# A change to a kernel

A Trainium2 kernel in raw Bass. Each change is traced through the code before it is run; then its result is given, and at the end why.

## The inputs

The reference program's inputs, by name, type and shape:

~~~text
x: float32 [4096, 128]
adj: float32 [4096, 4096]
L0_gnn_h0: float32 [4096, 128]
L0_gnn_a: float32 [256, 1]
L0_gnn_temp: float32 [5]
L0_ffn_gamma: float32 [128]
L0_ffn_beta: float32 [128]
L0_ffn_Wr: float32 [128, 8]
L0_ffn_br: float32 [8]
L0_ffn_W1: float32 [8, 128, 256]
L0_ffn_b1: float32 [8, 256]
L0_ffn_W2: float32 [8, 256, 128]
L0_ffn_b2: float32 [8, 128]
~~~

## The kernel

This version passes the check below. Parts that the changes do not touch are left out, as marked.

~~~python
from contextlib import ExitStack
import concourse.bass as bass
from concourse import mybir
P = 128
N = 4096
F = 128
T = N // P
SB = 4
W = SB * P
S = T // SB
CH = 4
JB = 2 * CH
B = T // JB
E = 8
# ... lines 15 to 25 left out
CAP = 2 * W
NT = (2 * CAP + E * (P - 1)) // P
ROWS = E * CAP + 2 * W
RT = 6
# ... lines 30 to 41 left out
def program(nc, x, adj, h0, a, temp, gamma, beta, Wr, br, W1, b1, W2, b2, out):
    with ExitStack() as ctx:
        def sb(name, shape, dt=F32):
            return ctx.enter_context(nc.sbuf_tensor(name, shape, dt))
        def sem(name):
            return ctx.enter_context(nc.semaphore(name))
# ... lines 48 to 54 left out
        y_dram = [nc.dram_tensor(f"y_dram{k}", (NT * P, F), F32, kind="Internal").ap() for k in range(PH)]
        w_dram = nc.dram_tensor("w_dram", (E, P, 2 * H), F32, kind="Internal").ap()
        edges = sb("edges", [P, T * N], U8)
        stage = sb("stage", [P, 4096])
        nat = sb("nat", [P, 2048])
        thr = sb("thr", [P, 2, W])
        v = sb("v", [P, 2, T, 2 * F], F16)
        sq = sb("sq", [P, T, 2, 6], BF16)
        ring = sb("ring", [P, 2, 4, W], BF16)
        t1 = sb("t1", [P, SB, 2 * F])
        xs = sb("xs", [P, SB, F])
        colmean = sb("colmean", [P, F])
        featsum = sb("featsum", [P, F])
        identb = sb("identb", [P, P], BF16)
        ident = sb("ident", [P, P])
        mean = sb("mean", [P, T])
        rstd = sb("rstd", [P, T])
        kpow = sb("kpow", [P, 2, T])
        mant = sb("mant", [P, 2, T])
        wts = sb("wts", [P, T, 4])
        cc = sb("cc", [P, T, 3])
        rs = sb("rs", [P, T])
        coe = sb("coe", [P, 12])
        f2 = sb("f2", [P, T])
        meancol = sb("meancol", [P, 1])
        loc = sb("loc", [P, 16, SB])
        small = sb("small", [P, 6, 8])
        acol = sb("acol", [P, 2])
# ... lines 83 to 98 left out
        hT1 = sb("hT1", [P, HH * W])
        hT = [nat[:, 0:1024].rearrange("p (k w) -> p k w", k=HH),
              hT1[:].rearrange("p (k w) -> p k w", k=HH)]
        w1s = [part.rearrange("p k (e h) -> p (k e) h", h=H) for part in hT]
        z = sb("z", [P, 2, W], F16)
        bound = sb("bound", [P, 8])
        signs = hT1[:].bitcast(U8).rearrange("p (c k h w r) -> p c r h k w", c=2, k=CH, h=2, r=2)
        twins = hT1[:].bitcast(BF16).rearrange("p (c w) -> p c w", c=2)
        level = z[:].rearrange("p k w -> p (k w)").bitcast(U8).rearrange("p (k q w) -> p k q w", k=2, q=2)
        level32 = z[:].rearrange("p k w -> p (k w)").bitcast(U32).rearrange("p (k q i) -> p k q i", k=2, q=2)
        codes8 = edges[:].bitcast(I8)
        codes32 = edges[:].bitcast(U32).rearrange("p (j s i) -> p j s i", j=T, s=S)
        scr = sb("scr", [P, SB * F])
        spare = edges[:].bitcast(F32).rearrange("p (j s i) -> p j s i", j=T, s=S)
        spare16 = edges[:].bitcast(F16).rearrange("p (j s i) -> p j s i", j=T, s=S)
        x2 = [spare[:, 0:SB, s, :] for s in range(S)]
        zrows = [spare16[:, SB:2 * SB, s, :] for s in range(ROUTED)]
        wtile = [spare[:, 8 + 2 * n:10 + 2 * n, 0:2, :] for n in range(RT)]
        w1t = [spare16[:, 8 + 2 * n, 0:2, :] for n in range(RT)]
        w2t = [spare[:, 9 + 2 * n, 0:2, :] for n in range(RT)]
        ztile = [spare16[:, 20 + n, 1, :] for n in range(RT)]
        ytile = [spare[:, 20 + n, 0, :] for n in range(RT)]
        zcol = [spare16[:, 26 + n, 0, :] for n in range(2)]
        htile = [spare[:, 28 + n, 0:2, :] for n in range(2)]
        back = [spare[:, 8:24, 2 + k, :] for k in range(PH)]
# ... lines 124 to 130 stand in the diff
        hots = zflat[:, 0:128].rearrange("p (h k t e) -> p h k t e", h=2, k=2, t=SB)
        hot = [hots[:, s % 2] for s in range(ROUTED)] + [scr0[:, 0:64].rearrange("p (k t e) -> p k t e", k=2, t=SB)] * 2
        moved = zflat[:, 128:256].rearrange("p (g e) -> p g e", e=E)
        slotf = zflat[:, 256:272].rearrange("p (h k t) -> p h k t", h=2, k=2)
        shift = zflat[:, 272:280]
        moves = zflat[:, 280:296]
        place = scr0[:, 64:96].rearrange("p (t e) -> p t e", e=E)
        both = scr0[:, 96:112].bitcast(BF16).rearrange("p (t e) -> p t e", e=E)
        before = scr0[:, 112:128].bitcast(BF16).rearrange("p (t e) -> p t e", e=E)
        chosen = scr1[:, 0:64].rearrange("p (k t e) -> p k t e", k=2, t=SB)
        total = scr1[:, 64:68].bitcast(BF16)
        first = scr1[:, 72:80]
        multiples = scr1[:, 80:88]
        count = scr1[:, 96:104]
        ahead = scr[:, 0:8 * NT].rearrange("p (n e) -> p n e", e=E)
        picked = scr[:, 8 * NT:16 * NT].rearrange("p (n e) -> p n e", e=E)
        upto = scr[:, 368:432].rearrange("p (e m) -> p e m", e=E)
        grid = scr[:, 432:496].rearrange("p (e m) -> p e m", e=E)
        tiles, ends = scr[:, 496:504], scr[:, 504:512]
        owner, begin = scr[:, 432:432 + NT], scr[:, 456:456 + NT]
        wflat = wts[:].rearrange("p t c -> p (t c)")
        slots = wflat[:, 0:8 * ROUTED].bitcast(U32).rearrange("p (s k t) -> p s k t", s=ROUTED, k=2)
        gate = wflat[:, 48:48 + 8 * ROUTED].rearrange("p (s k t) -> p s k t", s=ROUTED, k=2)
        expert = wflat[:, 96:96 + NT]
        parts = [scr[:].bitcast(F16).rearrange("p (t d) -> p t d", t=SB), t1[:].bitcast(F16)[:, :, 2 * F:4 * F]]
        below = t1[:, 2, F:F + P // 2].bitcast(BF16)
# ... lines 157 to 171 stand in the diff
        iota = sb("iota", [P, E])
        dead = sq[:].rearrange("p t g c -> p (t g c)").bitcast(F32)
        lg, top = [dead[:, n * 32:n * 32 + 32].rearrange("p (t e) -> p t e", e=E) for n in range(2)]
        tix = dead[:, 64:96].bitcast(U32).rearrange("p (t e) -> p t e", e=E)
        wfb = identb[:].bitcast(F32).rearrange("p (k t e) -> p k t e", k=2, t=SB)
        wf = [wfb] * (S - 1) + [spare[:, 8, 5, 0:64].rearrange("p (k t e) -> p k t e", k=2, t=SB)]
        wT = thr[0:E, 1, :]
        bank = [ctx.enter_context(nc.psum_tensor(f"bank{i}", [P, 512], F32)) for i in range(8)]
        sqb, tp = [bank[4], bank[5]], [bank[6], bank[7]]
        turned32 = [b[:].bitcast(U32).rearrange("p (k i) -> p k i", k=CH) for b in tp]
        acc1 = [[bank[2 * side + t // 2][:, t % 2 * 2 * F:(t % 2 + 1) * 2 * F] for t in range(SB)] for side in range(2)]
        fb = [bank[4]] * (S - 1) + [bank[0]]
        zturned = bank[5][:].bitcast(F16)[:, 0:2 * F]
        hb = [bank[5], bank[6]]
        yb = [bank[4], bank[7]]
        x_in = [sem(f"x_in{g}") for g in range(XG)]
        a_in, w_in = sem("a_in"), sem("w_in")
        const_done = sem("const_done")
        adj_in = [sem(f"adj_in{n}") for n in range(SLOTS)]
        ln_done, sq_done = sem("ln_done"), sem("sq_done")
        norm_done = [sem("norm_dve"), sem("norm_act")]
# ... lines 193 to 232 left out
        ty_done, ty_ready, sums_added, routed_out = (
            sem("ty_done"), sem("ty_ready"), sem("sums_added"), sem("routed_out"))
# ... lines 235 to 246 left out
        def row(ap, n):
            return ap.rearrange("(o n) -> o n", o=1).to_broadcast([P, n])
# ... lines 249 to 255 left out
        for k in range(PH):
            for r in range(NT + 2):
                unit = (2 * k + 3) * 2 * PAIRS + (2 * (r + LATE[k]) + 1 if k < PH - 1 else r + 2 * LATE[k])
                ROUNDS[unit] = (k, r)
        ALLT = PH * NT
# ... lines 261 to 264 left out
        def _(sp):
# ... lines 266 to 275 left out
            def thresholds(s):
                sp.dma_start(thr[:, 0, :].rearrange("p (t d) -> p t d", d=P),
                             thr_dram[ds(s * SB, SB), :].unsqueeze(0).to_broadcast([P, SB, P])
# ... lines 279 to 297 left out
            def clear(n):
# ... lines 299 to 302 left out
                zeros = scr[:].bitcast(F16)
                sp.dma_start(part[:, rows], zeros.unsqueeze(1).to_broadcast(list(part[:, rows].shape))
# ... lines 305 to 351 left out
            def load_tile(k, i):
                n = k * NT + i
                if n >= RT:
                    sp.wait_ge(ty_done, n - RT + 1)
                first_row = sp.value_load(itab[k][0:1, 1, i:i + 1])
                sp.dma_start(ztile[n % RT], z_dram[k % 2][ds(first_row, P), :]).then_inc(tile_in[n % RT], 16)
                owns = sp.value_load(itab[k][0:1, 0, i:i + 1])
                sp.dma_start(wtile[n % RT], w_dram[ds(owns, 1)].rearrange("o p (j c w) -> (o p) j c w", j=2, c=2)
                             ).then_inc(tile_in[n % RT], 16)
            for k in range(PH):
                sp.wait_ge(tables_ready, k + 1)
                sp.wait_ge(z_out[k], 16 * 4 * SB)
                for i in range(NT):
                    load_tile(k, i)
            for s in range(ROUTED, S):
                sp.wait_ge(dense_ready, s - ROUTED + 1)
                sp.dma_start(out_v[:, s * SB:(s + 1) * SB, :], x2[s]).then_inc(dense_out, 16)
            sp.wait_ge(dense_out, 32)
        raw = loc[:, 2:6].rearrange("p k t -> p (k t)")
        factors = raw.rearrange("p (t g) -> p t g", g=4)
        @block.gpsimd
        def _(pool):
# ... lines 374 to 379 stand in the diff
            nc.gpsimd.affine_select(out=identb[:], in_=identb[:], compare_op=ALU.not_equal, fill=1.0,
                                    base=0, pattern=[[-1, P]], channel_multiplier=1)
            nc.gpsimd.affine_select(out=ident[:], in_=ident[:], compare_op=ALU.not_equal, fill=1.0,
# ... lines 383 to 389 stand in the diff
            with nc.allow_non_contiguous_dma(reason="8 KiB of biases, once"):
                pool.dma_start(bcol[:], b1.rearrange("e (k h) -> h e k", h=P)).then_inc(w_in, 16)
            pool.wait_ge(max_ready, 1)
            nc.gpsimd.partition_all_reduce(gmax[:, 1:2], gmax[:, 0:1], P,
                                           bass.bass_isa.ReduceOp.max).then_inc(max_done, 1)
            pool.wait_ge(parts_ready, 1)
            for t in range(1, T, 2):
                hi, lo = v[:, 1, t, 0:F], v[:, 1, t, F:2 * F]
                nc.gpsimd.tensor_scalar(hi, xn[:, t], mant[:, 1, t:t + 1], None, ALU.mult)
                nc.gpsimd.tensor_scalar(quarter, xn[:, t], mant[:, 1, t:t + 1], None, ALU.mult)
                pool.drain()
                nc.gpsimd.tensor_tensor(lo, quarter, hi, ALU.subtract)
                pool.drain().then_inc(quarter_done, 1)
            nc.gpsimd.tensor_copy(wts[:, :, 0], pf[:, 10])
            nc.gpsimd.tensor_copy(wts[:, :, 2], pf[:, 11])
            nc.gpsimd.tensor_tensor(wts[:, :, 1], pf[:, 10], pf[:, 10], ALU.mult)
            nc.gpsimd.tensor_tensor(wts[:, :, 3], pf[:, 11], pf[:, 11], ALU.mult)
            pool.drain()
            def softmax_sums(s):
                sl = ds(s * SB, SB)
                nc.gpsimd.tensor_tensor(factors, factors, wts[:, sl, :], ALU.mult)
                pool.drain()
                nc.gpsimd.tensor_tensor(factors[:, :, 0:2], factors[:, :, 0:2], factors[:, :, 2:4], ALU.add)
                pool.drain()
                nc.gpsimd.tensor_scalar(loc[:, 6], factors[:, :, 0], 0.0, None, ALU.is_equal)
# ... lines 415 to 453 left out
                for t in range(SB):
                    if s + t == 0:
                        nc.gpsimd.tensor_copy(featsum[:], xs[:, t, :])
                    else:
                        nc.gpsimd.tensor_tensor(featsum[:], featsum[:], xs[:, t, :], ALU.add)
                    if t < SB - 1:
                        pool.drain()
                pool.drain().then_inc(features_added, 1)
            finish_rows(0)
            for s in range(2, S):
                if s > 2:
                    pool.wait_ge(parts_out, (s - 2) * 32)
                high_parts(s - 2, parts[1], 0)
                finish_rows(s - 1)
                add_features(s - 2)
            add_features(S - 2)
            finish_rows(S - 1)
            pool.wait_ge(ring_free, (S * PAIRS - CP) * 2 + RING)
            high_parts(S - 2, v[:, 1], (S - 2) * SB)
            pool.wait_ge(parts_out, (S - 2) * 32)
            nc.gpsimd.memset(scr[:], 0.0)
# ... lines 475 to 481 stand in the diff
                                    base=0, pattern=[[1, P]], channel_multiplier=-1)
            pool.drain().then_inc(route_const, 1)
            pool.wait_ge(ring_free, S * PAIRS * 2 + RING)
            high_parts(S - 1, v[:, 1], (S - 1) * SB)
            add_features(S - 1)
            pool.wait_ge(bounds_done, 1)
            nc.gpsimd.partition_all_reduce(bound[:, 2:4], bound[:, 0:2], P,
                                           bass.bass_isa.ReduceOp.max).then_inc(bounds_done, 1)
            def rows2(s):
                pool.dma_start(xs[:], x_v[:, ds(s * SB, SB), :]).then_inc(x2_in, 16)
                pool.dma_start(h0s, h0_v[:, ds(s * SB, SB), :]).then_inc(x2_in, 16)
                pool.dma_start(ft, feat_v[:, ds(s * SB, SB), :]).then_inc(x2_in, 16)
            def scatter_rows(s):
                pool.wait_ge(zrows_ready, s + 1)
                pool.wait_ge(slots_ready, s + 1)
                if s == 0:
                    pool.wait_ge(zero_out, ZEROS * 16)
                if s == 4:
                    pool.wait_ge(zt_done, NT)
                for k in range(2):
                    for t in range(SB):
# ... lines 503 to 506 left out
            def gather_rows(k):
                pool.wait_ge(y_slots, k + 1)
                for n in range(RT):
                    pool.wait_ge(y_out[n], 16 * len([g for g in range((k + 1) * NT) if g % RT == n]))
                for slot in range(2):
                    for t in range(2 * SB):
                        nc.gpsimd.indirect_dma_start(
# ... lines 514 to 516 left out
                            bounds_check=NT * P - 1).then_inc(gathered[k], 16)
# ... lines 518 to 528 left out
            nc.gpsimd.tensor_scalar(first, iota[:], float(CAP), None, ALU.mult)
            nc.gpsimd.tensor_scalar(multiples, iota[:], float(P), None, ALU.mult)
# ... lines 531 to 547 left out
        def _(act):
            act.wait_ge(temp_in, 16)
            nc.scalar.activation(coe[:, 5:10], coe[:, 0:5], ACT.Exp, scale=-1.0).then_inc(temp_exp, 1)
            def copy_columns(g):
                act.wait_ge(x_turned, g + 1)
                nc.scalar.activation(xnt[:, g * W:(g + 1) * W], bank[g % 7][:], ACT.Copy).then_inc(copied, 1)
# ... lines 554 to 583 left out
            def evacuate(s, t, side):
                nc.scalar.activation(t1[:, t, 0:F], acc1[side][t][:, 0:F], ACT.Copy,
# ... lines 586 to 591 left out
            def evacuate2(s):
# ... lines 593 to 595 left out
                for t in range(SB):
                    nc.scalar.activation(t1[:, t, 0:F], acc1[s % 2][t][:, 0:F], ACT.Copy,
# ... lines 598 to 633 left out
            nc.scalar.activation(thrT, bank[3][0:T, 0:P], ACT.Copy).then_inc(f1_copied, 1)
# ... lines 635 to 648 left out
            def gelu_tile(k, i):
                n = k * NT + i
# ... lines 651 to 653 left out
                if n >= 2:
                    act.wait_ge(ty_done, n - 1)
                for c in range(HH):
                    nc.scalar.activation(htile[n % 2][:, c, :], bank[6][:, c * P:(c + 1) * P], ACT.Gelu,
                                         bias=btab[k][:, i, c:c + 1], scale=bound[:, 6:7]).then_inc(th_ready, 1)
            def tile_round(unit):
                if unit in ROUNDS:
# ... lines 661 to 663 left out
                    if 0 <= r - 1 < NT:
# ... lines 665 to 667 left out
                    if r == NT + 1:
                        store_tile(k, NT - 1)
            def result_tile(k, i):
                n = k * NT + i
                act.wait_ge(ty_done, n + 1)
                if n >= RT:
                    act.wait_ge(y_out[n % RT], n // RT * 16)
                nc.scalar.activation(ytile[n % RT], bank[7][:, 0:F], ACT.Copy).then_inc(ty_ready, 1)
            def store_tile(k, i):
                n = k * NT + i
# ... lines 678 to 733 left out
        def _(dve):
# ... lines 735 to 744 left out
            for k in range(XG):
# ... lines 746 to 761 left out
                for t in range(2 * k * SB, (2 * k + 1) * SB):
                    ins = nc.vector.tensor_scalar(xn[:, t], xn[:, t], mean[:, t:t + 1], rstd[:, t:t + 1],
                                                  ALU.subtract, ALU.mult)
# ... lines 765 to 774 left out
            nc.vector.tensor_copy(pf[:, 1:3].rearrange("p k t -> p t k"),
                                  bank[7][:, 0:2 * T].rearrange("p (t k) -> p t k", k=2))
# ... lines 777 to 781 left out
            nc.vector.tensor_scalar(pf[:, 4], pf[:, 2], gmax[:, 1:2], None, ALU.subtract)
# ... lines 783 to 790 left out
            nc.vector.tensor_tensor(pf[:, 6], pf[:, 6], pf[:, 12], ALU.subtract)
            nc.vector.tensor_tensor(pf[:, 7], pf[:, 7], pf[:, 12], ALU.subtract)
# ... lines 793 to 804 left out
            nc.vector.tensor_copy(colmean[:], bank[7][:, P:P + F]).then_inc(colmean_in, 1)
# ... lines 806 to 811 left out
            for c in range(3):
# ... lines 813 to 815 left out
                if c < 2:
                    for k, src in enumerate((pf[:, 15:17], pf[:, 17:19])):
                        nc.vector.tensor_tensor(src, src, sqv[:, :, :, k, c], ALU.subtract)
                    dve.drain()
            dve.drain().then_inc(squares_ready, 1)
            def low_parts(src, jt, made, own, others):
# ... lines 822 to 826 left out
                for t, g in others + own:
                    if own and (t, g) == own[0]:
                        dve.drain()
                    ins = nc.vector.scalar_tensor_tensor(lo[:, g, jt + t], src[:, jt + t],
                                                         mant[:, g, jt + t:jt + t + 1],
                                                         hi[:, g, jt + t], ALU.mult, ALU.subtract)
# ... lines 833 to 852 left out
            def negative_masks(s, jt, pair, p, coded=False, units=(0, 1)):
                if not coded:
                    dve.wait_ge(code_done, pair + 1)
                for q in units:
                    dve.wait_ge(ring_free, pair * 2 + (q + 1))
                    nc.vector.tensor_scalar(by_tile(ring[:, 1, (2 * p + q) % 4, :]),
                                            by_pair(codes8[:, ds((jt + q) * N + s * W, W)]), float(NEG),
                                            kpow[:, 1, jt + q:jt + q + 1], ALU.is_equal, ALU.mult
# ... lines 861 to 865 left out
            def combine(s, t, side):
                dve.wait_ge(evac_done, s * SB + (t // 2 + 1) * 2)
                nc.vector.scalar_tensor_tensor(t1[:, t, 0:F], acc1[side][t][:, F:2 * F], cc[:, s * SB + t, 1:2],
                                               t1[:, t, 0:F], ALU.mult, ALU.add).then_inc(acc_free, 1)
# ... lines 870 to 875 left out
            def add_neighbours():
                nc.vector.tensor_tensor(xs[:], xs[:], t1[:, :, 0:F], ALU.add)
                dve.drain()
            def clamp():
                nc.vector.tensor_scalar(t1[:, :, 0:F], xs[:], -THRESH, THRESH, ALU.max, ALU.min)
                dve.drain()
            def shrink():
                nc.vector.tensor_tensor(xs[:], xs[:], t1[:, :, 0:F], ALU.subtract).then_inc(feat_ready, 1)
            def combine2(s):
                for t in range(SB):
                    dve.wait_ge(evac_done, (s + S) * SB + (t // 2 + 1) * 2)
                    nc.vector.scalar_tensor_tensor(t1[:, t, 0:F], acc1[s % 2][t][:, F:2 * F], cc[:, s * SB + t, 1:2],
                                                   t1[:, t, 0:F], ALU.mult, ALU.add).then_inc(acc_free, 1)
                dve.drain()
            def rest_parts(s, out, tile, g, ts, last):
                for t in ts:
                    dve.wait_ge(part_hi[g], s * SB + t + 1)
                    ins = nc.vector.scalar_tensor_tensor(out[g][:, tile + t, F:2 * F], xs[:, t, :],
                                                         mant[:, g, s * SB + t:s * SB + t + 1],
                                                         out[g][:, tile + t, 0:F], ALU.mult, ALU.subtract)
# ... lines 896 to 910 left out
                        levels(pair + 2)
                    if not s:
                        continue
                    if p == 1:
                        read_squares(s - 1)
                    if p == 2:
                        invert_sums(s - 1)
                    if s > 1 and 2 <= p < 6:
                        rest_parts(s - 2, parts, 0, (1, 1, 0, 0)[p - 2], (0, 1) if p % 2 == 0 else (2, 3), p == 5)
                    if 7 <= p < 7 + SB:
                        combine(s - 1, p - 7, (s - 1) % 2)
                    if p == 12:
                        add_mean(s - 1)
                    if p == 13:
                        add_neighbours()
                    if p == 14:
                        clamp()
                    if p == 15:
                        shrink()
            levels(0)
            codes(0)
# ... lines 932 to 944 stand in the diff
                nc.vector.tensor_tensor(loc[:, 0, 0:2], loc[:, 0, 0:2], loc[:, 1, 0:2], ALU.max)
                dve.drain()
                nc.vector.tensor_tensor(bound[:, 0:1], loc[:, 0, 0:1], loc[:, 0, 1:2], ALU.max)
# ... lines 948 to 954 stand in the diff
                nc.vector.tensor_scalar(wrs[:], wrs[:], gb[:, 0:1], None, ALU.mult)
                for k in range(2):
                    nc.vector.tensor_scalar(w1s[k], w1s[k], gb[:, 0:1], None, ALU.mult)
                dve.drain()
            def scales():
                dve.wait_ge(bounds_done, 2)
                nc.vector.tensor_scalar(bound[:, 2:4], bound[:, 2:4], 1e-18, None, ALU.max)
                dve.drain()
                nc.vector.tensor_scalar(bound[:, 4:6].bitcast(U32), bound[:, 2:4].bitcast(U32), 0x7F800000, None,
                                        ALU.bitwise_and)
                dve.drain()
                nc.vector.tensor_scalar(bound[:, 4:6], bound[:, 4:6], 2.0 ** -13, None, ALU.mult)
                dve.drain()
                nc.vector.reciprocal(bound[:, 2:4], bound[:, 4:6])
                nc.vector.tensor_tensor(bound[:, 6:7], bound[:, 4:5], bound[:, 5:6], ALU.mult)
                dve.drain().then_inc(weights_scaled, 1)
            def split_weights(q):
                src = w1s[q // 2][:, q % 2 * 2:q % 2 * 2 + 2]
                hi, lo = w1[:, 0, 2 * q:2 * q + 2], w1[:, 1, 2 * q:2 * q + 2]
                dve.wait_ge(w1_high, q + 1)
                nc.vector.scalar_tensor_tensor(lo, src, bound[:, 2:3], hi, ALU.mult,
                                               ALU.subtract).then_inc(w1_split, 1)
            def split_columns(s):
                dve.drain()
                if s == S - 1:
                    dve.wait_ge(h_done, E * HH)
                nc.vector.tensor_scalar(z[:, 0], xnT, bound[:, 3:4], None, ALU.mult)
                dve.drain()
                nc.vector.scalar_tensor_tensor(z[:, 1], xnT, bound[:, 3:4], z[:, 0], ALU.mult,
                                               ALU.subtract).then_inc(z_ready, 1)
            def split_rows(s):
                rows = t1[:, :, 0:F]
                nc.vector.tensor_scalar(zrows[s][:, :, 0:F], rows, bound[:, 3:4], None, ALU.mult)
                dve.drain()
                nc.vector.scalar_tensor_tensor(zrows[s][:, :, F:2 * F], rows, bound[:, 3:4], zrows[s][:, :, 0:F],
                                               ALU.mult, ALU.subtract).then_inc(zrows_ready, 1)
            def route_constants():
# ... lines 992 to 1006 stand in the diff
                dve.drain()
                nc.vector.tensor_scalar(rs[:], own[:], coe[:, 8:9], coe[:, 1:2], ALU.mult, ALU.add)
                dve.drain()
                nc.vector.tensor_tensor(cc[:], cc[:], rs[:].unsqueeze(2).to_broadcast([P, T, 3]), ALU.mult)
                dve.drain().then_inc(factors2_ready, 1)
            def layer_origin(s):
                dve.wait_ge(x2_in, s * 48 + 48)
                nc.vector.scalar_tensor_tensor(xs[:], h0s, coe[:, 11:12], xs[:], ALU.mult, ALU.add)
                dve.drain()
            def layer_features(s):
                for t in range(SB):
                    nc.vector.scalar_tensor_tensor(x2[s][:, t, :], ft[:, t, :], own[:, s * SB + t:s * SB + t + 1],
                                                   xs[:, t, :], ALU.mult, ALU.add)
                dve.drain().then_inc(x_used, 1)
            def attended(s):
                for t in range(SB):
                    nc.vector.scalar_tensor_tensor(t1[:, t, 0:F], colmean[:], cc[:, s * SB + t, 2:3],
                                                   t1[:, t, 0:F], ALU.mult, ALU.add)
                dve.drain()
            def add_rows(s):
                nc.vector.tensor_tensor(x2[s], x2[s], t1[:, :, 0:F], ALU.add)
# ... lines 1028 to 1038 left out
            def norm_rows(s):
# ... lines 1040 to 1042 left out
                for t in range(SB):
                    ins = nc.vector.tensor_scalar(t1[:, t, 0:F], x2[s][:, t, :], loc[:, 9, t:t + 1],
                                            loc[:, 12, t:t + 1], ALU.subtract, ALU.mult)
                ins.then_inc(xn2_ready, 1)
            def norm_columns(s):
                dve.wait_ge(xT_done, s + 1)
                nc.vector.tensor_copy(xnT, fb[s][:]).then_inc(xT_ready, 1)
            def two_largest(s):
                dve.wait_ge(lg_done, s + 1)
                nc.vector.tensor_tensor(lg, fb[s][:, 0:SB * E].rearrange("p (t e) -> p t e", e=E),
                                        brb[:].unsqueeze(1).to_broadcast([P, SB, E]), ALU.add)
# ... lines 1054 to 1059 left out
                nc.vector.tensor_tensor(small[:, 0, 0:SB], top[:, :, 1], top[:, :, 0], ALU.subtract).then_inc(gap_ready, 1)
# ... lines 1061 to 1063 left out
                for k in range(2):
                    nc.vector.tensor_tensor(hot[s][:, k], iota[:].unsqueeze(1).to_broadcast([P, SB, E]),
                                            top[:, :, 2 + k:3 + k].to_broadcast([P, SB, E]), ALU.is_equal)
# ... lines 1067 to 1078 left out
            def expert_weights(s):
# ... lines 1080 to 1085 left out
                else:
                    for k in range(2):
                        nc.vector.tensor_tensor(wf[s][:, k], hot[s][:, k],
                                                loc[:, 14 + k].unsqueeze(2).to_broadcast([P, SB, E]), ALU.mult)
                    dve.drain()
                    nc.vector.tensor_tensor(wf[s][:, 0], wf[s][:, 0], wf[s][:, 1], ALU.add).then_inc(wf_ready, 1)
            def token_slots(s):
                dve.wait_ge(rank_done, s + 1)
                nc.vector.tensor_tensor(place, fb[s][:, 0:SB * E].rearrange("p (t e) -> p t e", e=E),
                                        first.unsqueeze(1).to_broadcast([P, SB, E]), ALU.add)
                if s % 2:
                    nc.vector.tensor_copy(count, fb[s][:, SB * E:SB * E + E])
# ... lines 1098 to 1104 left out
            def over_tiles(ap):
                return ap.unsqueeze(1).to_broadcast([P, NT, E])
            def over_experts(ap):
                return ap.unsqueeze(2).to_broadcast([P, NT, E])
            def tile_counts():
                nc.vector.tensor_tensor(grid, count.unsqueeze(2).to_broadcast([P, E, E]),
                                        multiples.unsqueeze(1).to_broadcast([P, E, E]), ALU.is_gt)
                dve.drain()
                nc.vector.tensor_reduce(tiles, grid, X, ALU.add)
                dve.drain()
                nc.vector.tensor_tensor(grid, upto, tiles.unsqueeze(1).to_broadcast([P, E, E]), ALU.mult)
                dve.drain()
                nc.vector.tensor_reduce(ends, grid, X, ALU.add)
                dve.drain()
                nc.vector.tensor_tensor(ahead, over_tiles(ends), over_experts(steps), ALU.is_le)
                dve.drain()
            def tile_tables(k):
                nc.vector.tensor_reduce(owner, ahead, X, ALU.add)
                nc.vector.tensor_tensor(picked, ahead, over_tiles(tiles), ALU.mult)
                dve.drain()
                nc.vector.tensor_reduce(begin, picked, X, ALU.add)
                nc.vector.tensor_scalar(expert, owner, float(E - 1), None, ALU.min)
                dve.drain()
                nc.vector.tensor_tensor(begin, steps, begin, ALU.subtract)
                nc.vector.tensor_copy(itab[k][:, 0], expert)
                nc.vector.tensor_scalar(owner, owner, float(CAP), None, ALU.mult)
                dve.drain()
# ... lines 1132 to 1138 stand in the diff
                dve.drain()
                for c in range(HH):
                    nc.vector.tensor_tensor(picked, ahead, over_tiles(bcol[:, :, c]), ALU.mult)
                    dve.drain()
                    ins = nc.vector.tensor_reduce(btab[k][:, :, c], picked, X, ALU.add)
                    dve.drain()
                ins.then_inc(biases_ready, 1)
            def result_slots(k):
                nc.vector.tensor_tensor(shift, ends, tiles, ALU.subtract)
                dve.drain()
                nc.vector.scalar_tensor_tensor(shift, shift, float(P), first, ALU.mult, ALU.subtract)
                dve.drain()
                nc.vector.tensor_tensor(moved, zflat[:, 0:128].rearrange("p (g e) -> p g e", e=E),
                                        shift.unsqueeze(1).to_broadcast([P, 16, E]), ALU.mult)
                dve.drain()
                nc.vector.tensor_reduce(moves, moved, X, ALU.add)
                dve.drain()
                nc.vector.tensor_tensor(moves, moves, zflat[:, 256:272], ALU.add)
                dve.drain()
                nc.vector.tensor_copy(ytab[k].rearrange("p h k t -> p (h k t)"), moves).then_inc(y_slots, 1)
            def expert_biases(s):
                dve.wait_ge(wT_done, s - ROUTED + 1)
                nc.vector.tensor_copy(wT, fb[s][0:E, :]).then_inc(wT_ready, 1)
            def add_biases(s):
                dve.wait_ge(b2_done, s - ROUTED + 1)
                nc.vector.tensor_tensor(x2[s], x2[s], fb[s][:].rearrange("p (t d) -> p t d", d=F),
# ... lines 1165 to 1179 left out
            def turned_tile(k, i):
                n = k * NT + i
# ... lines 1182 to 1185 left out
            def tile_round(unit):
                if unit in ROUNDS:
                    k, r = ROUNDS[unit]
                    if r < NT:
# ... lines 1190 to 1231 left out
            for s in range(1, S):
                f = s - 1
                for p in range(PAIRS):
# ... lines 1235 to 1237 left out
                    if p == 1 and f == 0:
                        dve.wait_ge(mean_done, 1)
                        nc.vector.tensor_copy(colmean[:], bank[7][:, 0:F])
# ... lines 1241 to 1318 left out
        def _(pe):
# ... lines 1320 to 1322 left out
            def first_products(g):
                pe.wait_ge(copied, g + 1)
                for t in range(g * SB, (g + 1) * SB):
                    mm = nc.tensor.matmul(bank[7][:, 2 * t:2 * t + 2], xnt[:, t * P:(t + 1) * P], acol[:],
                                          start=True, stop=True)
                if g == NG - 1:
                    mm.then_inc(f_done, 1)
            for g in range(NG):
# ... lines 1331 to 1333 left out
                for t in range(SB):
                    tr = nc.tensor.transpose(bank[g % 7][:, t * P:(t + 1) * P], xn[:, g * SB + t], ident[:])
# ... lines 1336 to 1341 left out
            def sums(acc, jt, pair, p, ready=None, squares=None, units=(0, 1)):
                for q in units:
# ... lines 1344 to 1346 left out
                    for t in range(SB):
                        if lead:
                            pe.wait_ge(acc_free, ready[t])
                        for g in range(2):
                            lhs = ring[:, g, (2 * p + q) % 4, t * P:(t + 1) * P]
                            for k in range(2):
                                mm = nc.tensor.matmul(acc[t][:, g * F:(g + 1) * F], lhs,
# ... lines 1354 to 1356 left out
                            if squares is not None:
                                o = (t * 2 + g) * 6
                                mm = nc.tensor.matmul(squares[:, o:o + 6], lhs, sq[:, jt + q, g, :],
                                                      start=lead and g == 0 and t == 0, stop=False,
                                                      skip_group_check=True)
                    mm.then_inc(ring_free, 1)
# ... lines 1363 to 1384 left out
            nc.tensor.transpose(bank[3][0:T, 0:P], pf[:, 3], ident[:]).then_inc(f1_turned, 1)
            pe.wait_ge(diag_ready, 1)
            nc.tensor.matmul(bank[7][:, P:P + F], meancol[:].to_broadcast([P, P]), diag,
# ... lines 1388 to 1394 left out
            def rows_to_columns(s):
# ... lines 1396 to 1398 left out
                for t in range(SB):
                    tr = nc.tensor.transpose(fb[s][:, t * P:(t + 1) * P], t1[:, t, 0:F], ident[:])
                tr.then_inc(xT_done, 1)
            def logits(s):
                pe.wait_ge(xT_ready, s + 1)
                for t in range(SB):
                    mm = nc.tensor.matmul(fb[s][:, t * E:(t + 1) * E], xnT[:, t * P:(t + 1) * P], wrs[:],
                                          start=True, stop=True)
                mm.then_inc(lg_done, 1)
            def ranks(s):
                pe.wait_ge(hot_ready, s + 1)
                if s == 0:
                    pe.wait_ge(route_const, 1)
                nc.tensor.matmul(fb[s][:, 0:SB * E], below, both.rearrange("p t e -> p (t e)"), start=True, stop=False)
                mm = nc.tensor.matmul(fb[s][:, 0:SB * E], ones, before.rearrange("p t e -> p (t e)"),
                                      start=False, stop=True)
                if s % 2:
                    mm = nc.tensor.matmul(fb[s][:, SB * E:SB * E + E], ones, total, start=True, stop=True)
                mm.then_inc(rank_done, 1)
            def weights_to_columns(s):
                pe.wait_ge(wf_ready, s - ROUTED + 1)
                for t in range(SB):
                    tr = nc.tensor.transpose(fb[s][0:E, t * P:(t + 1) * P], wf[s][:, 0, t, :], ident[:])
                tr.then_inc(wT_done, 1)
# ... lines 1423 to 1429 stand in the diff
                n = k * NT + i
                pe.wait_ge(tile_in[n % RT], (n // RT + 1) * 32)
                if n:
                    pe.wait_ge(zt_ready, n)
                for c in range(2):
                    tr = nc.tensor.transpose(zturned[:, c * F:(c + 1) * F], ztile[n % RT][:, c * F:(c + 1) * F], identh)
                tr.then_inc(zt_done, 1)
            def hidden_tile(k, i):
                n = k * NT + i
                pe.wait_ge(zt_ready, n + 1)
                if n:
                    pe.wait_ge(th_ready, n * HH)
                for c in range(HH):
                    for a, b in ((0, 0), (0, 1), (1, 0)):
                        mm = nc.tensor.matmul(bank[6][:, c * P:(c + 1) * P], w1t[n % RT][:, a, c * P:(c + 1) * P],
                                              zcol[n % 2][:, b * F:(b + 1) * F], start=(a + b == 0), stop=(a == 1))
                mm.then_inc(th_done, 1)
            def rows_tile(k, i):
                n = k * NT + i
                pe.wait_ge(th_ready, n * HH + HH)
                if i == 0:
                    pe.wait_ge(tables_ready, k + 1)
                if n:
                    pe.wait_ge(ty_ready, n)
# ... lines 1454 to 1463 stand in the diff
                    if r < NT:
                        turn_tile(k, r)
                    if 0 <= r - 1 < NT:
                        hidden_tile(k, r - 1)
                    if 0 <= r - 2:
                        rows_tile(k, r - 2)
            def hidden(d, e):
                n = d * E + e
                for k in range(HH):
                    if n == 0:
                        pe.wait_ge(w1_split, E // 2)
                        pe.wait_ge(weights_in, 16)
                        pe.wait_ge(zt_ready, ALLT)
                        pe.wait_ge(th_ready, ALLT * HH)
                    if e == 0 and k == 0:
                        pe.wait_ge(z_ready, d + 1)
                    if n:
                        pe.wait_ge(h_ready, n * HH + k - 1)
                    for i, j in ((0, 0), (0, 1), (1, 0)):
                        mm = nc.tensor.matmul(hb[k][:], w1[:, i, e, k * P:(k + 1) * P], z[:, j],
                                              start=(i + j == 0), stop=(i == 1))
                    mm.then_inc(h_done, 1)
            def expert_rows(d, e):
                n = d * E + e
                pe.wait_ge(h_ready, n * HH + 2)
                if n == 0:
                    pe.wait_ge(ty_ready, ALLT)
                if n == 1:
                    pe.wait_ge(b2_added, 1)
                if n >= 2:
                    pe.wait_ge(y_added, n - 1)
                for t in range(SB):
                    for k in range(HH):
                        mm = nc.tensor.matmul(yb[(e + 1) % 2][:, t * F:(t + 1) * F],
# ... lines 1498 to 1504 stand in the diff
                if p >= PAIRS - 2 * CP:
                    pe.wait_ge(parts_done, p // CP + 1)
                sums(acc1[0], 2 * p, S * PAIRS + p, p, first_ready(S) if p == 0 else None)
                if p == 4:
                    pe.wait_ge(w1_in, 32)
                    for e in range(E):
                        for k in range(HH):
                            nc.tensor.matmul(bank[5][:, e * HH + k:e * HH + k + 1],
                                             w1s[e // 4][:, e % 4, k * P:(k + 1) * P], gb[:, 1:2], start=True, stop=True)
                    nc.tensor.matmul(bank[5][:, E * HH:E * HH + E], gb[:, 1:2].to_broadcast([P, P]), wrs[:],
                                     start=True, stop=True).then_inc(folded, 1)
                if p == PAIRS - 1:
                    pe.wait_ge(features_added, S)
                    nc.tensor.matmul(bank[7][:, 0:F], meancol[:].to_broadcast([P, P]), featsum[:],
                                     start=True, stop=True).then_inc(mean_done, 1)
            for s in range(1, S):
                f = s - 1
                for p in range(PAIRS):
                    for q in range(2):
                        sums(acc1[s % 2], 2 * p, (s + S) * PAIRS + p, p,
                             first_ready(S + s) if p == 0 else None, units=(q,))
                        tile_round((s * PAIRS + p) * 2 + q)
# ... lines 1527 to 1571 left out
~~~

## The check

Each version is built for the chip and then run in the instruction-level simulator with its race detector on. The run must end, and the outputs must be finite and agree with the reference within bounds. A version can fail by a data race, a semaphore race, a deadlock, NaN or inf, wrong values, a read of memory that it has not written, or a refusal by the build. The simulator fills memory that was never written with NaN and refuses most reads of bytes that still belong to an earlier tile. The race detector takes semaphore waits and drains, with what follows from them, as order. Queue order serves between TensorE's matmuls and transposes, except in the row-tile case below; on another engine it does not order a compute instruction's write after an earlier compute instruction's read, whatever the distance. It also counts as data races, when nothing orders them, two engines on one PSUM bank and 32-partition quadrant, reads included; two matmuls from different row tiles of one tiling mode into one bank and quadrant; and two Pool instructions in which different Q7 cores both read or both write the same 16 partitions, the cores being counted from each operand's start partition. A wait on an engine's compute instruction covers its earlier compute instructions. Most reads of SBUF or PSUM bytes last written under another tensor's name are refused, padding included.

## Change 1, to the kernel above

~~~diff
--- before.py
+++ after.py
@@ -124,7 +124,7 @@
         tab = [spare[:, 30, 1, :], spare[:, 31, 1, :], spare[:, 30, 2, :]]
         itab = [b[:, 0:2 * NT].bitcast(I32).rearrange("p (k n) -> p k n", k=2) for b in tab]
         ytab = [b[:, 96:112].bitcast(U32).rearrange("p (h k t) -> p h k t", h=2, k=2) for b in tab]
-        owned = [b[0:E, 112:124].bitcast(BF16) for b in tab]
+        owned = [b[0:96, 112:124].bitcast(BF16) for b in tab]
         btab = [b[:, 2 * NT:4 * NT].rearrange("p (n k) -> p n k", k=HH) for b in tab]
         scr0, scr1 = spare[:, 30, 0, :], spare[:, 31, 0, :]
         zflat = z[:].rearrange("p k w -> p (k w)").bitcast(F32)
@@ -157,15 +157,16 @@
         ones = t1[:, 2, F + P // 2:2 * F].bitcast(BF16)
         steps = t1[:, 3, F:F + NT]
         here = t1[:, 3, F + 24:F + 25]
-        b2p = [t1[0:E, 0, F:F + 64].bitcast(BF16), t1[0:E, 0, F + 64:2 * F].bitcast(BF16), t1[0:E, 1, F:F + 64].bitcast(BF16)]
-        b2rest = scr[0:E, 8 * NT:8 * NT + F]
+        b2p = t1[0:96, 0, F:F + 64].bitcast(BF16)
+        b2rest = scr[0:96, 8 * NT:8 * NT + F]
+        b2part = t1[0:96, 0, F + 64:2 * F].bitcast(BF16)
         identh = t1[:, 3, F + 32:F + 96].bitcast(F16)
         ft = nat[:, 1024:1536].rearrange("p (t d) -> p t d", d=F)
         h0s = nat[:, 1536:2048].rearrange("p (t d) -> p t d", d=F)
         xnT = thr[:, 0, :]
         wrs = sb("wrs", [P, E])
         own = f2
-        b2s = sb("b2s", [E, F])
+        b2s = sb("b2s", [96, F])
         bcol = sb("bcol", [P, E, HH])
         gb = sb("gb", [P, 2])
         brb = sb("brb", [P, E])
@@ -374,6 +375,7 @@
             nc.gpsimd.memset(identb[:], 0.0)
             nc.gpsimd.memset(ident[:], 0.0)
             nc.gpsimd.memset(meancol[:], 1.0 / N)
+            nc.gpsimd.memset(b2s[:], 0.0)
             nc.gpsimd.iota(iota[:], [[1, E]], base=0, channel_multiplier=0,
                            allow_small_or_imprecise_dtypes=True)
             pool.drain()
@@ -383,7 +385,8 @@
                                     base=0, pattern=[[-1, P]], channel_multiplier=1)
             pool.drain().then_inc(const_done, 1)
             pool.dma_start(wrs[:], Wr).then_inc(w_in, 16)
-            pool.dma_start(b2s[:], b2).then_inc(w_in, 16)
+            for c in range(3):
+                pool.dma_start(b2s[32 * c:32 * c + E], b2).then_inc(w_in, 16)
             pool.dma_start(gb[:, 0:1], gamma.rearrange("(d o) -> d o", o=1)).then_inc(w_in, 16)
             pool.dma_start(gb[:, 1:2], beta.rearrange("(d o) -> d o", o=1)).then_inc(w_in, 16)
             pool.dma_start(brb[:], row(br, E)).then_inc(w_in, 16)
@@ -475,7 +478,11 @@
             nc.gpsimd.memset(ones, 1.0)
             nc.gpsimd.memset(below, 1.0)
             nc.gpsimd.iota(steps, [[1, NT]], base=0, channel_multiplier=0, allow_small_or_imprecise_dtypes=True)
-            nc.gpsimd.iota(here, [[1, 1]], base=0, channel_multiplier=1, allow_small_or_imprecise_dtypes=True)
+            for c in range(3):
+                pool.drain()
+                nc.gpsimd.iota(here[32 * c:32 * c + 32], [[1, 1]], base=0, channel_multiplier=1,
+                               allow_small_or_imprecise_dtypes=True)
+            pool.drain()
             nc.gpsimd.tensor_copy(identh, ident[:])
             pool.drain()
             nc.gpsimd.affine_select(out=below, in_=below, compare_op=ALU.is_gt, fill=0.0,
@@ -932,13 +939,13 @@
             levels(1)
             for s in range(S):
                 superblock(s)
-            dve.wait_ge(w_in, 96)
+            dve.wait_ge(w_in, 128)
             def weight_bounds(k):
                 dve.wait_ge(w1_in, 32)
                 part = w1s[k // 2].rearrange("p e h -> p (e h)")
                 nc.vector.tensor_reduce(loc[:, k % 2, k // 2:k // 2 + 1], part, X, (ALU.max, ALU.min)[k % 2])
             def bounds():
-                dve.wait_ge(w_in, 96)
+                dve.wait_ge(w_in, 128)
                 dve.drain()
                 nc.vector.tensor_scalar(loc[:, 1, 0:2], loc[:, 1, 0:2], -1.0, None, ALU.mult)
                 dve.drain()
@@ -948,7 +955,7 @@
                 nc.vector.memset(bound[:, 1:2], 12.0)
                 dve.drain().then_inc(bounds_done, 1)
             def fold_affine():
-                dve.wait_ge(w_in, 96)
+                dve.wait_ge(w_in, 128)
                 dve.wait_ge(folded, 1)
                 nc.vector.tensor_tensor(bcol[:], bcol[:], bank[5][:, 0:E * HH].rearrange("p (e k) -> p e k", k=HH), ALU.add)
                 nc.vector.tensor_tensor(brb[:], brb[:], bank[5][:, E * HH:E * HH + E], ALU.add)
@@ -992,15 +999,16 @@
                 dve.wait_ge(route_ready, 1)
                 nc.vector.tensor_tensor(upto, iota[:].unsqueeze(1).to_broadcast([P, E, E]),
                                         iota[:].unsqueeze(2).to_broadcast([P, E, E]), ALU.is_le)
-                nc.vector.tensor_copy(b2p[0], b2s[:])
-                dve.drain()
-                nc.vector.tensor_tensor(b2rest, b2s[:], b2p[0], ALU.subtract)
-                dve.drain()
-                nc.vector.tensor_copy(b2p[1], b2rest)
-                dve.drain()
-                nc.vector.tensor_tensor(b2rest, b2rest, b2p[1], ALU.subtract)
-                dve.drain()
-                nc.vector.tensor_copy(b2p[2], b2rest)
+                nc.vector.tensor_copy(b2p, b2s[:])
+                dve.drain()
+                nc.vector.tensor_tensor(b2rest, b2s[:], b2p, ALU.subtract)
+                dve.drain()
+                nc.vector.tensor_copy(b2part, b2rest)
+                dve.drain()
+                nc.vector.tensor_tensor(b2rest, b2rest, b2part, ALU.subtract)
+                nc.vector.tensor_copy(b2p[32:64], b2part[32:64])
+                dve.drain()
+                nc.vector.tensor_copy(b2p[64:96], b2rest[64:96])
                 dve.drain()
             def row_factors():
                 nc.vector.tensor_scalar(own[:], rs[:], coe[:, 1:2], coe[:, 10:11], ALU.mult, ALU.add)
@@ -1132,7 +1140,7 @@
                 nc.vector.scalar_tensor_tensor(owner, begin, float(P), owner, ALU.mult, ALU.add)
                 dve.drain()
                 nc.vector.tensor_copy(itab[k][:, 1], owner)
-                nc.vector.tensor_scalar(owned[k][:, 0:NT], expert[0:E], here[0:E], None, ALU.is_equal)
+                nc.vector.tensor_scalar(owned[k][:, 0:NT], expert[0:96], here[0:96], None, ALU.is_equal)
                 dve.drain().then_inc(tables_ready, 1)
             def tile_biases(k):
                 nc.vector.tensor_tensor(ahead, over_tiles(iota[:]), over_experts(expert), ALU.is_equal)
@@ -1423,7 +1431,7 @@
             def expert_biases(s):
                 pe.wait_ge(wT_ready, s - ROUTED + 1)
                 for t in range(SB):
-                    mm = nc.tensor.matmul(fb[s][:, t * F:(t + 1) * F], wT[:, t * P:(t + 1) * P], b2s[:],
+                    mm = nc.tensor.matmul(fb[s][:, t * F:(t + 1) * F], wT[:, t * P:(t + 1) * P], b2s[0:E],
                                           start=True, stop=True)
                 mm.then_inc(b2_done, 1)
             def turn_tile(k, i):
@@ -1454,10 +1462,8 @@
                 for c in range(HH):
                     mm = nc.tensor.matmul(bank[7][:, 0:F], htile[n % 2][:, c, :], w2t[n % RT][:, c, :],
                                           start=(c == 0), stop=False)
-                for c in range(3):
-                    mm = nc.tensor.matmul(bank[7][:, 0:F], owned[k][:, i:i + 1].to_broadcast([E, P]), b2p[c],
-                                          start=False, stop=(c == 2))
-                mm.then_inc(ty_done, 1)
+                nc.tensor.matmul(bank[7][:, 0:F], owned[k][:, i:i + 1].to_broadcast([96, P]), b2p,
+                                 start=False, stop=True).then_inc(ty_done, 1)
             def tile_round(unit):
                 if unit in ROUNDS:
                     k, r = ROUNDS[unit]
@@ -1498,7 +1504,7 @@
                                               hT[n % 2][:, k, t * P:(t + 1) * P], w2s[:, e, k, :],
                                               start=(k == 0), stop=(k == HH - 1))
                 mm.then_inc(y_done, 1)
-            pe.wait_ge(w_in, 96)
+            pe.wait_ge(w_in, 128)
             for p in range(PAIRS):
                 if p < PAIRS - 2 * CP and p % CP == 0:
                     pe.wait_ge(v2_in[p // CP], 32)
~~~

### Trace

1. The hunks in order, without judgement.
- `owned` grows from partitions 0:8 to 0:96 of columns 112:124 in each `tab`.
- `b2p` becomes one 96-partition bf16 view at `t1[.., 0, F:F+64]`. `b2part` sits at `F+64:2F`, `b2rest` takes 96 partitions of `scr`, and `b2s` becomes `[96, F]`.
- Pool gains a memset of `b2s` and three DMAs of `b2` into rows 0, 32 and 64.
- `here` is made by three iotas of 32 partitions, with drains between.
- Three DVE waits on `w_in` go from 96 to 128.
- `route_constants` splits `b2s` over 96 partitions, then moves the middle and low parts into blocks 1 and 2.
- The `owned` compare reads `expert[0:96]` and `here[0:96]`.
- `expert_biases` takes `b2s[0:E]`.
- `rows_tile` replaces three K=8 matmuls with one K=96 matmul that carries `ty_done`.
- The PE wait on `w_in` becomes 128.

2. Sizes. CAP = 2*512 = 1024, so NT = (2048 + 8*127)//128 = 3064//128 = 23. `itab` takes columns 0:46, `btab` 46:92, `ytab` 96:112 and `owned` 112:124. The last is 12 words, or 24 bf16, of which 23 are written. `b2rest` takes `scr` 184:312, while `upto` starts at 368 and `ahead` ends at 184. `picked` (184:368) overlaps `b2rest`, and it is written only in `tile_tables`, on the same engine and after the closing `dve.drain()` of `route_constants`. `b2p` holds 64 words = 128 bf16 = F. `b2part` starts right after it and does not overlap. `b2s` still takes 512 bytes per partition, because an allocation of fewer partitions reserves those bytes on all of them.

3. Does the `w_in` total match? The DMAs are `wrs`, three of `b2s`, two of `gb`, `brb` and `bcol`: 8*16 = 128. The old count was 6*16 = 96. The three DVE waits and the PE wait all ask for the full 128, so no wait can be met by a partial mixture of increments. Whether an omitted region waits on `w_in` is not visible.

4. Is the memset of `b2s` ordered before the DMAs into it? The memset precedes the iota of `iota` and then `pool.drain()`. The DMAs come after `pool.drain().then_inc(const_done, 1)`. The three DMAs write rows 0:8, 32:40 and 64:72, which are disjoint. DVE reads all 96 rows after `dve.wait_ge(w_in, 128)`, and that wait follows from DMAs issued after the drain, so the zero rows are covered too. No row of `b2s` is unwritten, and the question is settled by these two drains and the wait.

5. Pool iotas. At c=1 the operand starts at partition 32, so core 0 is counted on 32..47, where core 2 wrote `steps`. The same happens between c=1 and c=2 for different partitions. The Trainium skill warns, in its GPSIMD engine reference, that consecutive Pool instructions are no barrier between the Q7 cores. Here each iota has `pool.drain()` in front of it, and another drain stands between the c=2 iota and `tensor_copy(identh, ident[:])`. Every change of start partition thus has a drain on both sides.

6. What values does `here` hold? With base 0 and multiplier 1, the design needs 0..31 in each block, that is, a channel counted from the operand's start partition. The Trainium skill does not say how iota numbers channels for a nonzero start. The cores are counted from the operand's start partition, which agrees with the relative reading. Under an absolute reading, blocks 1 and 2 would never match and only the bf16 high part of the bias would survive. That stays a residual risk, not something the printed lines show. Partitions 96:128 of `here` are no longer written, and the printed reader takes only `here[0:96]`.

7. The DVE split, instruction by instruction.
- `b2p` = bf16(b2s), drain.
- `b2rest` = b2s − b2p, drain. Both inputs start at partition 0.
- `b2part` = bf16(b2rest), drain.
- `b2rest` −= `b2part`, then, with no drain, `tensor_copy(b2p[32:64], b2part[32:64])`.
Could that missing drain hurt? The copy reads `b2part`, which was drained, and writes `b2p`, last read two drains earlier. Its neighbour touches `b2rest` and only reads `b2part`, so the two share nothing but a read.
- Drain, then `b2p[64:96]` takes `b2rest[64:96]`, whose writer is covered by that drain. A final drain follows.
Result: rows 0:8 hold high, 32:40 middle and 64:72 low. The other rows are zero, since b2s = 0 gives zero in each part. Starts 32 and 64 with 32 partitions keep input and output in one quadrant.

8. Do the wider writes meet older accesses of partitions 8:96? In `t1`, `parts[1]` covers `[:, :, F:2F]` on all partitions, and the old `b2p[0]` and `b2p[1]` already wrote row 0 of it on partitions 0:8. The orders available are whole-instruction or whole-DMA ones, such as `parts_out`, so they extend to other partitions. In `scr`, `upto` is already written on all 128 partitions after the same `route_ready` wait, within the zero source that `clear` reads. Who increments `route_ready` is left out. Printed evacuations touch only `t1[:, t, 0:F]`. For `tab`, `itab[k][:, 0]` is already written on all partitions just before `owned`. Who orders the last edge reads is unprinted, but they are met by that write first.

9. The `owned` compare. `expert` is computed on all P partitions from `owner`, and clipped to 7. In each block, exactly the row equal to the expert becomes 1, and rows 8..31 are 0. `here` comes before `route_const`, for which PE waits in `ranks(0)`. DVE then waits on `rank_done` in `token_slots` before the tables. All operands start at partition 0, and the pointer scalar is fp32 `[96,1]`.

10. The matmul. The stationary operand is `[96,128]`, a step-0 column broadcast, and the moving operand is bf16 `[96,128]`. The output is 128 fp32 columns of bank 7. Is K=96 legal from partition 0? It spans three 32-row groups, within the 128 rows. Would it be a different row tile of the same mode as the `htile` matmuls? Those have K=128 from row 0, and this starts at row 0 as well, so no second row tile of one mode is formed. Accumulation: c=0 has `start=True` and c=1 has `start=False`. The new one has `start=False, stop=True`, so the bits for the 128 columns are set and it adds. The sum is 1*high + 1*middle + 1*low, the same three terms as before.

11. Counts and waits. `ty_done` still rises by one per tile, on the last matmul, and matmuls complete in program order. The removed lines of `rows_tile` contain no waits. For i=0, `pe.wait_ge(tables_ready, k + 1)` precedes the reads of `owned` and `b2p`, and later tiles of the same k follow it on the queue. In a middle trip (k=1, i=5, n=28), the wait `ty_ready >= 28` protects bank 7 as before. In the last trip, i=22 reads column 22 of 24, which is written.

12. `expert_biases` contracts `wT` on `thr[0:8]` with `b2s[0:8]`: K=8 on both sides, and rows 0:8 hold the original fp32 bias, since `b2s` is not altered by the split.

13. Weighing. No fault follows from the printed lines. The riskiest new access is the set of offset iotas on `here`: the race side is closed by the `pool.drain()` inside the loop and after it, and the value side rests on block-relative numbering. The forecast is that the version runs and agrees with the reference, with wrong bias parts or an unseen neighbour in `t1` as the small remaining risk.

Verdict before the run: it passes the check (chance of passing: 87 in 100).

### Result

The version passed the check. It also gave the right result on a Trainium2 chip.

## Why change 1 passed

A near version failed with a data race:

~~~text
RaceCondition: Serialization hazard (Pool instruction with Q7 core 2 writing SBUF partitions 32-47 then Pool instruction with Q7 core 0 writing SBUF partitions 32-47): the earlier instruction is Pool instruction #279 and engine Pool is only synchronized with Pool instructions through #271 when the current instruction issues; two Q7 cores both reading, or both writing, the same 16 SBUF partitions at the same time can corrupt data and hang the Pool engine (seen on trn2 hardware). Make the Pool engine wait for the earlier instruction's completion before it issues the current one.
Earlier instruction:
[cut]
~~~

From that version to this one:

~~~diff
--- before.py
+++ after.py
@@ -480,6 +480,8 @@
             nc.gpsimd.iota(steps, [[1, NT]], base=0, channel_multiplier=0, allow_small_or_imprecise_dtypes=True)
             for c in range(3):
+                pool.drain()
                 nc.gpsimd.iota(here[32 * c:32 * c + 32], [[1, 1]], base=0, channel_multiplier=1,
                                allow_small_or_imprecise_dtypes=True)
+            pool.drain()
             nc.gpsimd.tensor_copy(identh, ident[:])
             pool.drain()
~~~

The weakest place is the set of three iotas that writes `here` at starts 0, 32 and 64. The cores are counted from each operand's start. `nc.gpsimd.iota(steps, ...)` covers all partitions from start 0, so core 2 writes 32-47. The iota on `here[32:64]` makes core 0 write those same partitions. At c=2, core 0 takes 64-79, which core 4 had in `steps`.

The rule comes from the message: two cores that both write the same 16 partitions, with no completion order, can corrupt data and hang the Pool engine. The Trainium skill adds that consecutive Pool instructions are no barrier between Q7 cores.

The near version lacked exactly the `pool.drain()` in the loop and the one after it. Its message gives core 2, then core 0, writing 32-47, with Pool synchronized only through #271 while the earlier instruction is #279. That pair is likely `steps` and the c=1 iota; the message as printed names neither.

In this version the in-loop drain completes `steps` before the offset iotas. The drain after the loop closes the other direction: `tensor_copy(identh, ident[:])` starts at 0, so core 4 writes 64-79 after core 0 did at c=2. That last pair without its drain alone was not run. The chip gave the right result too.

The trace in hindsight. Step 5 decided it: it named core 0 against core 2 on 32-47 and closed it with the drains. One clause in it is false: "The same happens between c=1 and c=2". The c=1 iota writes 32-63 and the c=2 iota 64-95, which share no partitions; c=2 meets `steps`, cores 4 and 5. Step 2 is false where it says that `picked` is written only in `tile_tables`: `tile_biases` writes it too, but on the same engine and outside `route_constants`, so the verdict does not change. Step 6 left the iota numbering open. The pass shows only that the outputs meet the check, since the size of the error from losing the middle and low bias parts was not worked out. Step 8 leaned on left-out lines for the order around `t1`, `scr` and `route_ready`; the run reported no race there. The counts recomputed (128 for `w_in`, NT = 23, the `scr` ranges, n = 28) hold.

To carry over. When a full-width Pool instruction is split into pieces starting at other partitions, recount the Q7 cores from each operand's start and check for a drain before the first shifted piece and after the last, against the full-width neighbours too.
